# A change to a kernel

A Trainium2 kernel in Tile for eight cores. Each change is traced through the code before it is run; then its result is given, and at the end why.

## The inputs

From the reference program:

~~~python
kernel_name = 'mk_macaron_d1_jaxref_r8_cf4d0b'
~~~

The reference program's inputs, by name, type and shape, before any split over the cores:

~~~text
L0_attn_x: bfloat16 [32, 256, 128]
L0_attn_Wq: bfloat16 [128, 256]
L0_attn_Wk: bfloat16 [128, 256]
L0_attn_Wv: bfloat16 [128, 128]
L0_attn_Wo: bfloat16 [128, 128]
L0_ffn_W1: bfloat16 [128, 512]
L0_ffn_b1: bfloat16 [512]
L0_ffn_A1: bfloat16 [3, 128, 8]
L0_ffn_B1: bfloat16 [3, 8, 512]
L0_ffn_R1: bfloat16 [128, 3]
L0_ffn_W2: bfloat16 [512, 128]
L0_ffn_b2: bfloat16 [128]
L0_ffn_A2: bfloat16 [3, 512, 8]
L0_ffn_B2: bfloat16 [3, 8, 128]
L0_ffn_R2: bfloat16 [512, 3]
~~~

## The kernel

This version passes the check below. Lines that stand in the diff are not repeated here, as marked.

~~~python
from contextlib import ExitStack
import concourse.bass as bass
from concourse import mybir
from concourse.libnrt import (
    PhysicalAddress,
    get_dma_mask_from_physical,
    logical_to_physical_core_id,
)
ACT = mybir.ActivationFunctionType
ALU = mybir.AluOpType
AX = mybir.AxisListType
F32 = mybir.dt.float32
BF16 = mybir.dt.bfloat16
NB = 4
EPS_LN = 1e-5
# ... lines 16 to 310 stand in the diff
                            src = logical_to_physical_core_id(arm.logical + r, 0)
                            inc += bin(get_dma_mask_from_physical(src, p0)).count("1")
                        cc.wait_inc(cc.sems[b], inc, acquire=[recv[:, b]])
                        nc.sync.dma_start(out=outv[:, 0, b], in_=xo[b][:])
                        nc.sync.dma_start(out=outv[:, 1:8, b], in_=recv[:, b, 1:8])
                    else:
                        cc.remote_dma(
                            recv[:, b, rank],
                            xo[b][:],
                            remote_sem=cc.sems[b],
                            pid=dst.pnc,
# ... lines 322 to 343 stand in the diff
~~~

## The check

Each version is built for the chip and then run in the instruction-level simulator with its race detector on. The run must end, and the outputs must be finite and agree with the reference within bounds. A version can fail by a data race, a semaphore race, a deadlock, NaN or inf, wrong values, a read of memory that it has not written, or a refusal by the build. The simulator fills memory that was never written with NaN and refuses most reads of bytes that still belong to an earlier tile. Tile gives a tile its slot at its first write; tiles of one tag take their slots in the order in which the code first writes them, while other ready work may be reordered; a deadlock over slots is found when the kernel is built.

## Change 1, to the kernel above

~~~diff
--- before.py
+++ after.py
@@ -16,295 +16,518 @@
 EPS_Z = 1e-12
 def input_shard_spec():
     return {"L0_attn_x": (("core_a", "core_b", "hbm"), None, None)}
-def interleave(*streams):
-    live = [[g, n, 0] for g, n in streams]
-    while live:
-        live.sort(key=lambda s: (s[2] + 0.5) / s[1])
-        s = live[0]
+LAT = {"PE": 220, "ACT": 150, "DVE": 130, "POOL": 150, "SP": 0}
+class Task:
+    def __init__(self, gen, prio, t=0.0):
+        self.gen, self.prio, self.t = gen, prio, t
+        self.end = t
+        self.eng = None
+        self.req = None
+class Flow:
+    def __init__(self, slots, weight):
+        self.free, self.ev, self.tasks = {}, {}, []
+        self.slots, self.count, self.weight = slots, {}, weight
+        self.cur = None
+    def add(self, gen, prio, t=0.0):
+        task = Task(gen, prio, t)
+        self.tasks.append(task)
+    def post(self, key, extra=0.0):
+        self.ev[key] = self.cur.t + extra
+    def rel(self, tag, n):
+        self.ev[(tag, n)] = self.cur.t
+    def _next(self, task, val=None):
+        self.cur = task
         try:
-            next(s[0])
-            s[2] += 1
+            task.req = task.gen.send(val)
         except StopIteration:
-            live.remove(s)
-def chain(*gens):
-    for g in gens:
-        yield from g
+            self.tasks.remove(task)
+    def _start(self, task):
+        kind, arg = task.req
+        if kind == "wait":
+            return (max(task.t, self.ev[arg]), None) if arg in self.ev else None
+        if kind == "get":
+            n = self.count.get(arg, 0)
+            if n < self.slots[arg]:
+                return task.t, n
+            old = (arg, n - self.slots[arg])
+            return (max(task.t, self.ev[old]), n) if old in self.ev else None
+        best = None
+        for e, d in arg.items():
+            ready = task.t - (LAT[e] - 60 if task.eng == e and e in ("DVE", "POOL") else 0)
+            if task.eng == e == "PE":
+                ready = task.t - 200
+            at = max(ready, self.free.get(e, 0.0))
+            if best is None or at + d < best[2]:
+                best = (at, e, at + d)
+        return best[0], best[1]
+    def run(self):
+        for task in list(self.tasks):
+            self._next(task)
+        while self.tasks:
+            pick = None
+            for task in list(self.tasks):
+                while task in self.tasks and task.req[0] == "wait" and task.req[1] in self.ev:
+                    t = self.ev[task.req[1]]
+                    if t > task.t:
+                        task.t, task.eng = t, None
+                    self._next(task)
+                if task not in self.tasks:
+                    continue
+                got = self._start(task)
+                if got is None:
+                    continue
+                key = (got[0] + self.weight * task.prio, task.prio)
+                if pick is None or key < pick[0]:
+                    pick = (key, task, got)
+            assert pick is not None, [t.req for t in self.tasks]
+            _, task, (at, val) = pick
+            kind, arg = task.req
+            if kind == "get":
+                self.count[arg] = val + 1
+                if at > task.t:
+                    task.t, task.eng = at, None
+            else:
+                task.end = at + arg[val]
+                self.free[val] = task.end
+                task.t = task.end + LAT[val]
+                task.eng = val
+            self._next(task, val)
+def op(**durs):
+    return ("op", durs)
+def get(tag):
+    return ("get", tag)
+def wait(*key):
+    return ("wait", key)
 def kernel(tc, ins, outs):
     nc = tc.nc
     out = outs[0]
     x_in = ins["L0_attn_x"]
     with ExitStack() as st:
         cst = st.enter_context(tc.tile_pool(name="cst", bufs=1))
-        act = st.enter_context(tc.tile_pool(name="act", bufs=1))
-        wrk = st.enter_context(tc.tile_pool(name="wrk", bufs=3))
+        per = st.enter_context(tc.tile_pool(name="per", bufs=1))
         apool = st.enter_context(tc.tile_pool(name="apool", bufs=8))
         psS = st.enter_context(tc.tile_pool(name="psS", bufs=2, space=bass.MemoryType.PSUM))
-        psF = st.enter_context(tc.tile_pool(name="psF", bufs=2, space=bass.MemoryType.PSUM))
-        psA = st.enter_context(tc.tile_pool(name="psA", bufs=1, space=bass.MemoryType.PSUM))
+        psH = st.enter_context(tc.tile_pool(name="psH", bufs=2, space=bass.MemoryType.PSUM))
+        psM = st.enter_context(tc.tile_pool(name="psM", bufs=4, space=bass.MemoryType.PSUM))
         psY = st.enter_context(tc.tile_pool(name="psY", bufs=1, space=bass.MemoryType.PSUM))
-        def from_S(dt=F32):
-            return psS.tile([128, 1024], dt, name="S", tag="S")
-        def from_F(dt=F32):
-            return psF.tile([128, 512], dt, name="fm", tag="fm")
-        def from_A(dt=F32):
-            return psA.tile([128, 512], dt, name="am", tag="am")
-        nc.scalar.preload_act_table_set("natural_log_exp_and_others")
-        idn = cst.tile([128, 128], BF16, name="idn")
-        nc.gpsimd.memset(idn[:], 1.0)
-        nc.gpsimd.affine_select(idn[:], idn[:], pattern=[[1, 128]], compare_op=ALU.is_equal, fill=0.0, base=0, channel_multiplier=-1)
-        epsl = cst.tile([128, 1], F32, name="epsl")
-        nc.vector.memset(epsl[:], EPS_LN)
-        b1z = cst.tile([128, 512], BF16, name="b1z")
-        nc.vector.memset(b1z[:], 0.0)
-        b2z = cst.tile([128, 128], BF16, name="b2z")
-        nc.vector.memset(b2z[:], 0.0)
-        NZ = 6
-        zgs = cst.tile([128, NZ, 2, 128], BF16, name="zgs")
-        nc.vector.memset(zgs[:, :, :, 24:128], 0.0)
-        nc.vector.memset(zgs[:, :, :, 24:25], 1.0)
+        def tile_S():
+            return psS.tile([128, 1024], F32, name="S", tag="S")
+        def tile_H():
+            return psH.tile([128, 512], F32, name="H", tag="H")
+        def tile_M(dt):
+            return psM.tile([128, 256 if dt == BF16 else 128], dt, name="M", tag="M")
+        flow = Flow({"S": 2, "H": 2, "M": 4, "Y": 1, "A": 8}, 150.0)
         xb = [cst.tile([128, 2, 128], BF16, name=f"xb{b}") for b in range(NB)]
         def load_x(b):
             nc.sync.dma_start(out=xb[b][:], in_=x_in[b].rearrange("(p j) d -> p j d", j=2))
+        raw1 = cst.tile([128, 27], BF16, name="raw1")
+        raww1 = cst.tile([128, 512], BF16, name="raww1")
+        rawqk = cst.tile([128, 512], BF16, name="rawqk")
+        rawv = cst.tile([128, 128], BF16, name="rawv")
         ra1 = cst.tile([128, 27], BF16, name="ra1")
         w1 = cst.tile([128, 512], BF16, name="w1")
         ra2 = cst.tile([128, 4, 27], BF16, name="ra2")
         w2 = cst.tile([128, 4, 128], BF16, name="w2")
-        wq = cst.tile([128, 256], BF16, name="wq")
-        wk = cst.tile([128, 256], BF16, name="wk")
+        wqk = cst.tile([128, 512], BF16, name="wqk")
         wv = cst.tile([128, 128], BF16, name="wv")
         wo = cst.tile([128, 128], BF16, name="wo")
+        b1z = cst.tile([128, 512], BF16, name="b1z")
+        b2z = cst.tile([128, 128], BF16, name="b2z")
         load_x(0)
-        nc.scalar.dma_start(out=ra1[:, 0:3], in_=ins["L0_ffn_R1"][:, :])
-        nc.scalar.dma_start(
-            out=ra1[:, 3:27].rearrange("d (e r) -> d e r", e=3),
+        nc.scalar.dma_start(out=raw1[:, 0:3], in_=ins["L0_ffn_R1"][:, :])
+        nc.sync.dma_start(
+            out=raw1[:, 3:27].rearrange("d (e r) -> d e r", e=3),
             in_=ins["L0_ffn_A1"][:, :, :].rearrange("e d r -> d e r"),
         )
+        nc.scalar.preload_act_table_set("natural_log_exp_and_others")
+        nc.sync.dma_start(out=raww1[:], in_=ins["L0_ffn_W1"][:, :])
         load_x(1)
-        nc.scalar.dma_start(out=w1[:], in_=ins["L0_ffn_W1"][:, :])
+        epsl = cst.tile([128, 1], F32, name="epsl")
+        nc.vector.memset(epsl[:], EPS_LN)
+        idn = cst.tile([128, 128], BF16, name="idn")
+        nc.gpsimd.memset(idn[:], 1.0)
+        nc.gpsimd.affine_select(idn[:], idn[:], pattern=[[1, 128]], compare_op=ALU.is_equal, fill=0.0, base=0, channel_multiplier=-1)
+        nc.vector.memset(b1z[:], 0.0)
+        nc.vector.memset(b2z[:], 0.0)
         nc.sync.dma_start(out=b1z[0:24, :], in_=ins["L0_ffn_B1"][:, :, :].rearrange("e r h -> (e r) h"))
         nc.sync.dma_start(out=b1z[24:25, :], in_=ins["L0_ffn_b1"][:].rearrange("(o h) -> o h", o=1))
-        nc.scalar.dma_start(out=ra2[:, :, 0:3], in_=ins["L0_ffn_R2"][:, :].rearrange("(c p) e -> p c e", p=128))
+        nc.sync.dma_start(out=ra2[:, :, 0:3], in_=ins["L0_ffn_R2"][:, :].rearrange("(c p) e -> p c e", p=128))
         for e in range(3):
             nc.sync.dma_start(
                 out=ra2[:, :, 3 + 8 * e : 11 + 8 * e],
                 in_=ins["L0_ffn_A2"][e].rearrange("(c p) r -> p c r", p=128),
             )
-        nc.scalar.dma_start(out=w2[:], in_=ins["L0_ffn_W2"][:, :].rearrange("(c p) d -> p c d", p=128))
+        nc.sync.dma_start(out=w2[:], in_=ins["L0_ffn_W2"][:, :].rearrange("(c p) d -> p c d", p=128))
         nc.sync.dma_start(out=b2z[0:24, :], in_=ins["L0_ffn_B2"][:, :, :].rearrange("e r h -> (e r) h"))
         nc.sync.dma_start(out=b2z[24:25, :], in_=ins["L0_ffn_b2"][:].rearrange("(o h) -> o h", o=1))
-        for t, n in ((wk, "Wk"), (wq, "Wq"), (wv, "Wv"), (wo, "Wo")):
-            nc.sync.dma_start(out=t[:], in_=ins["L0_attn_" + n][:, :])
+        nc.sync.dma_start(out=rawqk[:, 0:256], in_=ins["L0_attn_Wq"][:, :])
+        nc.sync.dma_start(out=rawqk[:, 256:512], in_=ins["L0_attn_Wk"][:, :])
+        nc.sync.dma_start(out=rawv[:], in_=ins["L0_attn_Wv"][:, :])
         load_x(2)
         load_x(3)
+        nc.sync.dma_start(out=wo[:], in_=ins["L0_attn_Wo"][:, :])
+        NZ = 2 * NB
+        zgs = cst.tile([128, NZ, 2, 128], BF16, name="zgs")
+        nc.vector.memset(zgs[:, 0:2, :, 24:128], 0.0)
+        cmat = cst.tile([128, 128], BF16, name="cmat")
+        nc.vector.tensor_scalar(cmat[:], idn[:], -1.0 / 128.0, None, ALU.add)
+        hm = cst.tile([128, 8], F32, name="hm")
+        nc.gpsimd.memset(hm[:], 1.0)
+        nc.gpsimd.affine_select(hm[:], hm[:], pattern=[[-16, 8]], compare_op=ALU.is_ge, fill=0.0, base=0, channel_multiplier=1)
+        nc.gpsimd.affine_select(hm[:], hm[:], pattern=[[16, 8]], compare_op=ALU.is_ge, fill=0.0, base=15, channel_multiplier=-1)
         qz = [cst.tile([128, 2, 8, 256], BF16, name=f"qz{k}") for k in range(2)]
-        nc.gpsimd.memset(qz[0][:], 0.0)
         tri = cst.tile([128, 256], BF16, name="tri")
         nc.gpsimd.memset(tri[:], 1.0)
         nc.gpsimd.affine_select(tri[:], tri[:], pattern=[[1, 256]], compare_op=ALU.is_ge, fill=0.0, base=0, channel_multiplier=-1)
         vaug = [cst.tile([128, 2, 16, 9], BF16, name=f"vaug{k}") for k in range(2)]
         for k in range(2):
             nc.gpsimd.memset(vaug[k][:], 1.0)
+        nc.gpsimd.memset(zgs[:, 2:NZ, :, 24:128], 0.0)
         nc.gpsimd.memset(qz[1][:], 0.0)
-        def layernorm_T(src, ps):
-            stt = wrk.tile([128, 2, 6], F32, name="stt")
-            mv = wrk.tile([128, 2, 2], F32, name="mv")
-            rs = wrk.tile([128, 2], F32, name="rs")
-            xn = wrk.tile([128, 2, 128], BF16, name="xn")
-            for t in range(2):
-                nc.vector.bn_stats(stt[:, t, :], src(t))
-            for t in range(2):
-                nc.vector.bn_aggr(mv[:, t, :], stt[:, t, :])
-            nc.scalar.activation(rs[:], mv[:, :, 1], ACT.Ln, bias=epsl[:], scale=1.0)
-            nc.scalar.activation(rs[:], rs[:], ACT.Exp, scale=-0.5)
-            for t in range(2):
-                nc.vector.tensor_scalar(xn[:, t, :], src(t), mv[:, t, 0:1], rs[:, t : t + 1], ALU.subtract, ALU.mult)
-            tp = ps(BF16)
-            for t in range(2):
-                nc.tensor.transpose(tp[:, 128 * t : 128 * t + 128], xn[:, t, :], idn[:])
-            return tp
-        zslot = [0]
-        def gates(g, ps):
-            mx = wrk.tile([128, 2], F32, name="mx")
-            ee = wrk.tile([128, 2, 3], F32, name="ee")
-            sm = wrk.tile([128, 2], F32, name="sm")
-            rc = wrk.tile([128, 2], F32, name="rc")
-            nc.vector.reduce_max(mx[:], g[:, :, 0:3], axis=AX.X)
-            nc.vector.tensor_tensor(ee[:], g[:, :, 0:3], mx[:].unsqueeze(2).to_broadcast([128, 2, 3]), ALU.subtract)
-            nc.scalar.activation(ee[:], ee[:], ACT.Exp)
-            yield
-            nc.vector.reduce_sum(sm[:], ee[:], axis=AX.X)
-            nc.vector.reciprocal(rc[:], sm[:])
-            nc.vector.scalar_tensor_tensor(ee[:], ee[:], 0.125, rc[:].unsqueeze(2).to_broadcast([128, 2, 3]), ALU.mult, ALU.mult)
-            zg = zgs[:, zslot[0] % NZ]
-            zslot[0] += 1
-            nc.vector.tensor_tensor(
-                zg[:, :, 0:24].rearrange("p t (e r) -> p t e r", e=3),
-                g[:, :, 3:27].rearrange("p t (e r) -> p t e r", e=3),
-                ee[:].unsqueeze(3).to_broadcast([128, 2, 3, 8]),
-                ALU.mult,
-            )
-            yield
-            tp = ps(BF16)
-            for t in range(2):
-                nc.tensor.transpose(tp[:, 128 * t : 128 * t + 128], zg[:, t, :], idn[:])
-            zt = wrk.tile([128, 256], BF16, name="zt")
-            nc.vector.tensor_copy(zt[:], tp[:, 0:256])
-            yield
-            return zt
         def mm(o, lhsT, rhs, start, stop):
             nc.tensor.matmul(o, lhsT=lhsT, rhs=rhs, start=start, stop=stop, skip_group_check=True)
-        FFN_STEPS = 12
-        def ffn(src, res, dst, ps):
-            tp = layernorm_T(lambda t: src[:, t, :], ps)
-            yield
-            xnT = wrk.tile([128, 256], BF16, name="xnT")
-            nc.vector.tensor_copy(xnT[:], tp[:, 0:256])
-            gp = ps()
-            g = gp[:, 0:64].rearrange("p (t c) -> p t c", c=32)
-            for t in range(2):
-                mm(g[:, t, 0:27], xnT[:, 128 * t : 128 * t + 128], ra1[:], True, True)
-            yield
-            zt = yield from gates(g, ps)
-            h = wrk.tile([128, 4, 256], BF16, name="h")
-            for c2 in range(2):
-                hp = ps()
-                for k in range(2):
-                    c = 2 * c2 + k
-                    o = hp[:, 256 * k : 256 * k + 256]
-                    mm(o, w1[:, 128 * c : 128 * c + 128], xnT[:], k == 0, False)
-                for k in range(2):
-                    c = 2 * c2 + k
-                    o = hp[:, 256 * k : 256 * k + 256]
-                    mm(o, b1z[:, 128 * c : 128 * c + 128], zt[:], False, k == 1)
-                nc.scalar.activation(h[:, 2 * c2 : 2 * c2 + 2, :].rearrange("p a b -> p (a b)"), hp[:, 0:512], ACT.Relu)
-                yield
-            gp = ps()
-            g = gp[:, 0:64].rearrange("p (t c) -> p t c", c=32)
+        def center(n, parts):
+            i = yield get("H")
+            p = tile_H()
+            src = parts[0][2]
+            yield op(PE=n * 0.83)
+            mm(p[:, 0:n], cmat[:], src, True, True)
+            for dst, (a, b), _, scale in parts:
+                e = yield op(ACT=60 + 0.83 * (b - a), DVE=70 + 1.04 * (b - a))
+                if e == "ACT":
+                    nc.scalar.activation(dst, p[:, a:b], ACT.Copy, scale=scale)
+                else:
+                    nc.vector.tensor_scalar(dst, p[:, a:b], scale, None, ALU.mult)
+            flow.rel("H", i)
+        epsname = {}
+        def stats(key, src, rs, extra):
+            stt = per.tile([128, 2, 6], F32, name=f"stt{key}")
+            mv = per.tile([128, 2, 2], F32, name=f"mv{key}")
+            ln = per.tile([128, 2], F32, name=f"ln{key}")
+            for t in range(2):
+                yield op(DVE=202)
+                nc.vector.bn_stats(stt[:, t, :], src[:, t, :])
+            yield op(DVE=150)
+            for t in range(2):
+                nc.vector.bn_aggr(mv[:, t, :], stt[:, t, :])
+            yield op(ACT=188)
+            nc.scalar.activation(ln[:], mv[:, :, 1], ACT.Ln, bias=epsl[:], scale=1.0)
+            yield op(ACT=95)
+            nc.scalar.activation(rs[:], ln[:], ACT.Exp, scale=-0.5)
+            yield from extra(ln)
+        def gates(key, g, rs, zg):
+            nm = per.tile([128, 2], F32, name=f"nm{key}")
+            nb = per.tile([128, 2], F32, name=f"nb{key}")
+            ee = per.tile([128, 2, 3], F32, name=f"ee{key}")
+            sm = per.tile([128, 2], F32, name=f"sm{key}")
+            rc = per.tile([128, 2], F32, name=f"rc{key}")
+            yield op(DVE=71)
+            nc.vector.reduce_max(nm[:], g[:, :, 0:3], axis=AX.X, negate=True)
+            yield op(DVE=75)
+            nc.vector.tensor_tensor(nb[:], nm[:], rs[:], ALU.mult)
+            yield op(ACT=196)
+            for t in range(2):
+                nc.scalar.activation(
+                    ee[:, t, :], g[:, t, 0:3], ACT.Exp, scale=rs[:, t : t + 1], bias=nb[:, t : t + 1], accum_out=sm[:, t : t + 1]
+                )
+            yield op(DVE=80)
+            nc.vector.reciprocal(rc[:], sm[:])
+            yield op(DVE=240)
+            for t in range(2):
+                nc.vector.scalar_tensor_tensor(
+                    zg[:, t, 0:24].rearrange("p (e r) -> p e r", e=3),
+                    g[:, t, 3:27].rearrange("p (e r) -> p e r", e=3),
+                    rc[:, t : t + 1],
+                    ee[:, t, :].unsqueeze(2).to_broadcast([128, 3, 8]),
+                    ALU.mult,
+                    ALU.mult,
+                )
+        def transposed(key, src0, src1, perm=False):
+            i = yield get("M")
+            tp = tile_M(BF16)
+            yield op(PE=140)
+            nc.tensor.transpose(tp[:, 0:128], src0, idn[:])
+            nc.tensor.transpose(tp[:, 128:256], src1, idn[:])
+            o = per.tile([128, 256], BF16, name=f"tr{key}")
+            e = yield op(DVE=198, ACT=264)
+            if e == "ACT":
+                nc.scalar.copy(o[:], tp[:])
+            else:
+                nc.vector.tensor_copy(o[:], tp[:])
+            flow.rel("M", i)
+            return o
+        def relu(h, c2, hp):
+            e = yield op(ACT=478, DVE=598)
+            o = h[:, 2 * c2 : 2 * c2 + 2, :].rearrange("p a b -> p (a b)")
+            if e == "ACT":
+                nc.scalar.activation(o, hp[:, 0:512], ACT.Relu)
+            else:
+                nc.vector.tensor_scalar(o, hp[:, 0:512], 0.0, None, ALU.max)
+        def ffn(key, n, src, dst, done):
+            rs = per.tile([128, 2], F32, name=f"rs{key}")
+            hr = per.tile([128, 2], F32, name=f"hr{key}")
+            zg = zgs[:, n]
+            def extra(ln):
+                yield op(ACT=95)
+                nc.scalar.activation(zg[:, :, 24], ln[:], ACT.Exp, scale=0.5)
+                flow.post((key, "rs"))
+                yield op(POOL=150)
+                nc.gpsimd.tensor_scalar(hr[:], rs[:], 0.5, None, ALU.mult)
+                flow.post((key, "hr"))
+            flow.add(stats(key, src, rs, extra), flow.cur.prio + 0.1, flow.cur.t)
+            flow._next(flow.tasks[-1])
+            flow.cur = None
+            yield ("wait", "start")
+            xT = yield from transposed(key, src[:, 0, :], src[:, 1, :])
+            i = yield get("M")
+            g = tile_M(F32)[:, 0:64].rearrange("p (t c) -> p t c", c=32)
+            yield op(PE=50)
+            for t in range(2):
+                mm(g[:, t, 0:27], xT[:, 128 * t : 128 * t + 128], ra1[:], True, True)
+            i0 = yield get("H")
+            hp = tile_H()
+            yield op(PE=256)
+            for k in range(2):
+                mm(hp[:, 256 * k : 256 * k + 256], w1[:, 128 * k : 128 * k + 128], xT[:], k == 0, False)
+            yield ("wait", (key, "rs"))
+            yield from gates(key + "a", g, rs, zg)
+            flow.rel("M", i)
+            zt = yield from transposed(key + "z", zg[:, 0, :], zg[:, 1, :])
+            h = per.tile([128, 4, 256], BF16, name=f"h{key}")
+            yield op(PE=256)
+            for k in range(2):
+                mm(hp[:, 256 * k : 256 * k + 256], b1z[:, 128 * k : 128 * k + 128], zt[:], False, k == 1)
+            pe_t = flow.cur.t
+            yield from relu(h, 0, hp)
+            flow.rel("H", i0)
+            t_relu0 = flow.cur.t
+            flow.cur.t, flow.cur.eng = pe_t, "PE"
+            i1 = yield get("H")
+            hp = tile_H()
+            yield op(PE=512)
+            for k in range(2):
+                mm(hp[:, 256 * k : 256 * k + 256], w1[:, 256 + 128 * k : 384 + 128 * k], xT[:], k == 0, False)
+            for k in range(2):
+                mm(hp[:, 256 * k : 256 * k + 256], b1z[:, 256 + 128 * k : 384 + 128 * k], zt[:], False, k == 1)
+            yield from relu(h, 1, hp)
+            flow.rel("H", i1)
+            flow.cur.t = max(flow.cur.t, t_relu0)
+            i = yield get("M")
+            g = tile_M(F32)[:, 0:64].rearrange("p (t c) -> p t c", c=32)
+            yield op(PE=200)
             for t in range(2):
                 for c in range(4):
                     mm(g[:, t, 0:27], h[:, c, 128 * t : 128 * t + 128], ra2[:, c, :], c == 0, c == 3)
-            yield
-            zt = yield from gates(g, ps)
-            op = ps()
-            o = op[:, 0:256].rearrange("p (t c) -> p t c", c=128)
+            i2 = yield get("H")
+            o = tile_H()[:, 0:256].rearrange("p (t c) -> p t c", c=128)
+            yield op(PE=512)
             for t in range(2):
                 for c in range(4):
-                    mm(o[:, t, :], h[:, c, 128 * t : 128 * t + 128], w2[:, c, :], c == 0, False)
-                mm(o[:, t, :], zt[:, 128 * t : 128 * t + 128], b2z[:], False, True)
-            yield
-            nc.vector.scalar_tensor_tensor(dst[:], o, 0.5, res[:], ALU.mult, ALU.add)
-            yield
-        xTs, kTs = {}, {}
-        APRE_STEPS = 4
-        def apre(b, src, ps):
-            tp = layernorm_T(lambda t: src[:, t, :], ps)
-            yield
-            xT = wrk.tile([128, 256], BF16, name="xT")
-            nc.vector.tensor_copy(
-                xT[:].rearrange("d (p j) -> d j p", j=2), tp[:, 0:256].rearrange("d (j p) -> d j p", j=2)
+                    mm(o[:, t, :], h[:, c, 128 * t : 128 * t + 128], w2[:, c, :], c == 0 and t == 0, False)
+            flow.cur.t -= 512
+            yield from gates(key + "b", g, rs, zg)
+            flow.rel("M", i)
+            zt = yield from transposed(key + "y", zg[:, 0, :], zg[:, 1, :])
+            yield op(PE=128)
+            for t in range(2):
+                mm(o[:, t, :], zt[:, 128 * t : 128 * t + 128], b2z[:], False, t == 1)
+            yield ("wait", (key, "hr"))
+            yield op(DVE=420)
+            for t in range(2):
+                nc.vector.scalar_tensor_tensor(dst[:, t, :], o[:, t, :], hr[:, t : t + 1], src[:, t, :], ALU.mult, ALU.add)
+            flow.rel("H", i2)
+            flow.post(done)
+        kTs = {}
+        def copy_any(dst, src, n):
+            e = yield op(ACT=60 + 0.83 * n, DVE=70 + 1.04 * n)
+            if e == "ACT":
+                nc.scalar.copy(dst, src)
+            else:
+                nc.vector.tensor_copy(dst, src)
+        def apre(b, src):
+            key = f"A{b}"
+            rs = per.tile([128, 2], F32, name=f"rs{key}")
+            def none(ln):
+                return
+                yield
+            yield from stats(key, src, rs, none)
+            dg = per.tile([128, 2, 128], BF16, name=f"dg{key}")
+            yield op(DVE=220)
+            for t in range(2):
+                nc.vector.tensor_scalar(dg[:, t, :], idn[:], rs[:, t : t + 1], None, ALU.mult)
+            i = yield get("H")
+            tp = tile_H()
+            yield op(PE=140)
+            for t in range(2):
+                mm(tp[:, 128 * t : 128 * t + 128], src[:, t, :], dg[:, t, :], True, True)
+            xT = per.tile([128, 256], BF16, name=f"xT{key}")
+            yield from copy_any(
+                xT[:].rearrange("d (p j) -> d j p", j=2), tp[:, 0:256].rearrange("d (j p) -> d j p", j=2), 256
             )
-            qp = ps()
+            flow.rel("H", i)
+            i = yield get("H")
+            qp = tile_H()
+            yield op(PE=256)
             for hf in range(2):
-                mm(qp[:, 256 * hf : 256 * hf + 256], wq[:, 128 * hf : 128 * hf + 128], xT[:], True, True)
-            qT = wrk.tile([128, 2, 256], BF16, name="qT")
-            nc.vector.tensor_copy(qT[:].rearrange("p a b -> p (a b)"), qp[:, 0:512])
+                mm(qp[:, 256 * hf : 256 * hf + 256], wqk[:, 128 * hf : 128 * hf + 128], xT[:], True, True)
+            t_x = flow.cur.t
+            qT = per.tile([128, 2, 256], BF16, name=f"qT{key}")
+            if b >= 2:
+                yield wait("Sdone", b - 2)
+            yield from copy_any(qT[:].rearrange("p a b -> p (a b)"), qp[:, 0:512], 512)
+            flow.rel("H", i)
+            t_q = flow.cur.t
             z = qz[b % 2]
-            for h in range(8):
-                nc.sync.dma_start(out=z[16 * h : 16 * h + 16, :, h, :], in_=qT[16 * h : 16 * h + 16, :, :])
-            yield
-            kp = ps()
+            def fill():
+                if b == 0:
+                    for hf in range(2):
+                        for h2 in range(4):
+                            yield op(DVE=260)
+                            for h in (2 * h2, 2 * h2 + 1):
+                                nc.vector.tensor_scalar(z[:, hf, h, :], qT[:, hf, :], hm[:, h : h + 1], None, ALU.mult)
+                            flow.post(("q", b, hf, h2 // 2))
+                else:
+                    for h in range(8):
+                        yield op(SP=550)
+                        nc.sync.dma_start(out=z[16 * h : 16 * h + 16, :, h, :], in_=qT[16 * h : 16 * h + 16, :, :])
+                    for hf in range(2):
+                        for h2 in range(2):
+                            flow.post(("q", b, hf, h2), 2000)
+            me = flow.cur
+            flow.add(fill(), me.prio, t_q)
+            flow._next(flow.tasks[-1])
+            flow.cur = me
+            me.t, me.eng = t_x, None
+            i = yield get("H")
+            kp = tile_H()
+            yield op(PE=256)
             for hf in range(2):
-                mm(kp[:, 256 * hf : 256 * hf + 256], wk[:, 128 * hf : 128 * hf + 128], xT[:], True, True)
-            kT = wrk.tile([128, 2, 256], BF16, name="kT")
-            nc.scalar.copy(kT[:].rearrange("p a b -> p (a b)"), kp[:, 0:512])
+                mm(kp[:, 256 * hf : 256 * hf + 256], wqk[:, 256 + 128 * hf : 384 + 128 * hf], xT[:], True, True)
+            kT = per.tile([128, 2, 256], BF16, name=f"kT{key}")
+            yield from copy_any(kT[:].rearrange("p a b -> p (a b)"), kp[:, 0:512], 512)
             kTs[b] = kT
-            yield
-            vp = ps()
+            flow.rel("H", i)
+            flow.post(("k", b))
+            i = yield get("H")
+            vp = tile_H()
+            yield op(PE=128)
             for kb in range(2):
                 mm(vp[:, 128 * kb : 128 * kb + 128], xT[:, 128 * kb : 128 * kb + 128], wv[:], True, True)
-            nc.vector.tensor_copy(
+            if b >= 2:
+                yield wait("AVdone", b - 2)
+            yield from copy_any(
                 vaug[b % 2][:, :, :, 0:8].rearrange("p k h e -> p (k h) e"),
                 vp[:, 0:256].rearrange("p (kh e) -> p kh e", e=8),
+                256,
             )
-            yield
-        AMAIN_STEPS = 10
-        def amain(b, x1b, x2b):
-            kT, z, va = kTs[b], qz[b % 2], vaug[b % 2]
+            flow.rel("H", i)
+            flow.post(("v", b))
+        TILES = ((0, 0, 0), (0, 0, 1), (1, 0, 0), (0, 1, 0), (0, 1, 1), (1, 1, 0))
+        As = {}
+        def squares(b):
+            yield wait("k", b)
+            kT, z = kTs[b], qz[b % 2]
+            for n, (kb, hf, g4) in enumerate(TILES):
+                yield wait("q", b, hf, g4 if kb == 0 else 1)
+                i = yield get("S")
+                S = tile_S()
+                yield op(PE=530)
+                for s in range(2):
+                    o = S[:, 512 * s : 512 * s + 512]
+                    if kb == 0:
+                        h0 = 4 * g4 + 2 * s
+                        mm(o, kT[:, hf, 0:128], z[:, hf, h0 : h0 + 2, :], True, True)
+                    else:
+                        mm(o, kT[:, hf, 128:256], z[:, hf, 4 * s : 4 * s + 4, 128:256], True, True)
+                t_pe = flow.cur.t
+                if n == 5:
+                    flow.post(("Sdone", b))
+                me = flow.cur
+                flow.add(square(b, n, S, i), me.prio, t_pe)
+                flow._next(flow.tasks[-1])
+                flow.cur = me
+                me.eng = "PE"
+        def square(b, n, S, i):
+            kb, hf, g4 = TILES[n]
+            ia = yield get("A")
+            A = apool.tile([128, 1024], BF16, name="A")
+            yield op(ACT=904)
+            nc.scalar.activation(A[:], S[:], ACT.Square, scale=0.25, bias=1.0)
+            flow.rel("S", i)
+            nh = 8 if kb else 4
+            yield op(POOL=1033 if kb else 579)
+            dg = A[:].rearrange("p (h c) -> p h c", h=nh)[:, :, 0:128]
+            nc.gpsimd.affine_select(dg, dg, pattern=[[0, nh], [1, 128]], compare_op=ALU.is_ge, fill=0.0, base=0, channel_multiplier=-1)
+            As[b, n] = (A, ia)
+            flow.post(("A", b, n))
+        def finish(b, x1b, x2b):
+            key = f"Y{b}"
+            va = vaug[b % 2]
             vf = va[:].rearrange("p k h e -> p k (h e)")
+            yield wait("v", b)
+            yield wait("A", b, 0)
+            iy = yield get("Y")
             yp = psY.tile([128, 512], F32, name="yp", tag="yp")
             y = yp[:, 0:288].rearrange("p (t c) -> p t c", c=144)
+            yield op(PE=220)
             mm(y[:, 0, :], tri[:, 0:128], vf[:, 0, :], True, False)
             mm(y[:, 1, :], tri[:, 128:256], vf[:, 0, :], False, False)
             mm(y[:, 1, :], tri[:, 0:128], vf[:, 1, :], False, False)
-            pend = []
-            def av(last):
-                kind, hf, h0, A = pend.pop(0)
-                for i in range(4 if kind == 0 else 8):
-                    hd = 8 * hf + h0 + i
-                    o = [y[:, t, 9 * hd : 9 * hd + 9] for t in range(2)]
-                    if kind == 0:
+            for n, (kb, hf, g4) in enumerate(TILES):
+                yield wait("A", b, n)
+                A, ia = As[b, n]
+                yield op(PE=200)
+                for i in range(8 if kb else 4):
+                    hd = 8 * hf + 4 * g4 + i
+                    if kb == 0:
                         for t in range(2):
-                            mm(o[t], A[:, 256 * i + 128 * t : 256 * i + 128 * t + 128], va[:, 0, hd, :], False, False)
+                            mm(y[:, t, 9 * hd : 9 * hd + 9], A[:, 256 * i + 128 * t : 256 * i + 128 * t + 128], va[:, 0, hd, :], False, False)
                     else:
-                        mm(o[1], A[:, 128 * i : 128 * i + 128], va[:, 1, hd, :], False, last and i == 7)
-            for kind, hf, h0 in ((0, 0, 0), (0, 0, 4), (1, 0, 0), (0, 1, 0), (0, 1, 4), (1, 1, 0)):
-                S = from_S()
-                for s in range(2):
-                    if kind == 0:
-                        mm(S[:, 512 * s : 512 * s + 512], kT[:, hf, 0:128], z[:, hf, h0 + 2 * s : h0 + 2 * s + 2, :], True, True)
-                    else:
-                        mm(S[:, 512 * s : 512 * s + 512], kT[:, hf, 128:256], z[:, hf, 4 * s : 4 * s + 4, 128:256], True, True)
-                A = apool.tile([128, 1024], BF16, name="A")
-                nc.scalar.activation(A[:], S[:], ACT.Square, scale=0.25, bias=1.0)
-                n = 4 if kind == 0 else 8
-                dg = A[:].rearrange("p (h c) -> p h c", h=n)[:, :, 0:128]
-                nc.gpsimd.affine_select(dg, dg, pattern=[[0, n], [1, 128]], compare_op=ALU.is_ge, fill=0.0, base=0, channel_multiplier=-1)
-                pend.append((kind, hf, h0, A))
-                yield
-                if len(pend) > 2:
-                    av(False)
-            while pend:
-                av(len(pend) == 1)
-            yield
+                        mm(y[:, 1, 9 * hd : 9 * hd + 9], A[:, 128 * i : 128 * i + 128], va[:, 1, hd, :], False, n == 5 and i == 7)
+                flow.rel("A", ia)
+            flow.post(("AVdone", b))
             y4 = y.rearrange("p t (h e) -> p t h e", e=9)
-            rd = wrk.tile([128, 2, 16], F32, name="rd")
+            rd = per.tile([128, 2, 16], F32, name=f"rd{key}")
+            yn = per.tile([128, 2, 128], BF16, name=f"yn{key}")
+            yield op(DVE=98)
             nc.vector.tensor_scalar(rd[:], y4[:, :, :, 8], 2.0 * EPS_Z, None, ALU.add)
+            yield op(DVE=269)
             nc.vector.reciprocal(rd[:], rd[:])
-            yn = wrk.tile([128, 2, 128], BF16, name="yn")
+            yield op(DVE=335)
             nc.vector.tensor_tensor(
                 yn[:].rearrange("p t (h e) -> p (t h) e", e=8),
                 yp[:, 0:288].rearrange("p (th e) -> p th e", e=9)[:, :, 0:8],
                 rd[:].rearrange("p t h -> p (t h)").unsqueeze(2).to_broadcast([128, 32, 8]),
                 ALU.mult,
             )
-            yield
-            tp = from_A(BF16)
-            for t in range(2):
-                nc.tensor.transpose(tp[:, 128 * t : 128 * t + 128], yn[:, t, :], idn[:])
-            yT = wrk.tile([128, 256], BF16, name="yT")
-            nc.scalar.copy(yT[:], tp[:, 0:256])
-            yield
-            op = from_A()
+            flow.rel("Y", iy)
+            yT = yield from transposed(key, yn[:, 0, :], yn[:, 1, :])
+            i = yield get("H")
+            o = tile_H()
             yv = yT[:].rearrange("f (p j) -> f j p", j=2)
+            yield op(PE=128)
             for j in range(2):
-                mm(op[:, 128 * j : 128 * j + 128], yv[:, j, :], wo[:], True, True)
+                mm(o[:, 128 * j : 128 * j + 128], yv[:, j, :], wo[:], True, True)
+            yield op(DVE=331)
             nc.vector.tensor_tensor(
-                x2b[:].rearrange("p t c -> p (t c)"), op[:, 0:256], x1b[:].rearrange("p t c -> p (t c)"), ALU.add
+                x2b[:].rearrange("p t c -> p (t c)"), o[:, 0:256], x1b[:].rearrange("p t c -> p (t c)"), ALU.add
             )
-            yield
-        x1 = [act.tile([128, 2, 128], F32, name=f"x1_{b}") for b in range(NB)]
-        x2 = [act.tile([128, 2, 128], F32, name=f"x2_{b}") for b in range(NB)]
-        xo = [act.tile([128, 2, 128], BF16, name=f"xo_{b}") for b in range(NB)]
-        recv = act.tile([128, NB, 8, 2, 128], BF16, name="recv")
+            flow.rel("H", i)
+            flow.post(("x2", b))
+        x1 = [per.tile([128, 2, 128], BF16, name=f"x1_{b}") for b in range(NB)]
+        x2 = [per.tile([128, 2, 128], BF16, name=f"x2_{b}") for b in range(NB)]
+        xo = [per.tile([128, 2, 128], BF16, name=f"xo_{b}") for b in range(NB)]
+        recv = per.tile([128, NB, 8, 2, 128], BF16, name="recv")
         outv = out.rearrange("(r b) (p j) d -> p r b j d", r=8, j=2)
         with tc.collective(replica_groups=[list(range(8))], shared_outs=[recv[:]], sems=NB) as cc:
+            state = {"first": True}
             def ship(b):
                 for arm in tc.SwitchCoreId([mybir.EngineType.Pool, mybir.EngineType.SP], n=128):
                     rank = arm.logical % 8
                     p0 = logical_to_physical_core_id(arm.logical - rank, 0)
                     dst = PhysicalAddress.from_phys(p0)
                     if rank == 0:
-                        if b == 0:
+                        if state["first"]:
                             cc.wait_entry_barrier(synchronizes=[recv[:]])
                         inc = 0
                         for r in range(1, 8):
@@ -322,22 +545,35 @@
                             routing_id=dst.rid,
                             dma_engine_mask=get_dma_mask_from_physical(int(arm), p0),
                         )
-            def f1(b, ps):
-                return (ffn(xb[b], xb[b], x1[b], ps), FFN_STEPS)
-            def f2(b, ps):
-                return (ffn(x2[b], x2[b], xo[b], ps), FFN_STEPS)
-            def ap(b, ps):
-                return (apre(b, x1[b], ps), APRE_STEPS)
-            def am(b):
-                return (amain(b, x1[b], x2[b]), AMAIN_STEPS)
-            interleave(f1(0, from_F), f1(1, from_S))
-            interleave(ap(0, from_A))
-            interleave(am(0), f1(2, from_F), ap(1, from_A))
-            interleave(am(1), f1(3, from_F), ap(2, from_A))
-            interleave(am(2), f2(0, from_F), ap(3, from_A))
-            interleave(am(3), f2(1, from_F))
-            ship(0)
-            ship(1)
-            interleave(f2(2, from_F), f2(3, from_S))
-            ship(2)
-            ship(3)
+                state["first"] = False
+            def first(b):
+                yield from ffn(f"F{b}", b, xb[b], x1[b], ("x1", b))
+            def second(b):
+                yield wait("x1", b)
+                yield from apre(b, x1[b])
+            def third(b):
+                yield wait("x2", b)
+                yield from ffn(f"G{b}", NB + b, x2[b], xo[b], ("xo", b))
+            def send(b):
+                yield wait("xo", b)
+                yield wait("A", NB - 1, 5)
+                yield op(POOL=600)
+                ship(b)
+            flow.ev["start"] = 0.0
+            flow.add(center(27, ((ra1[:, 0:3], (0, 3), raw1[:], 1.0), (ra1[:, 3:27], (3, 27), raw1[:], 0.125))), -3, 2500)
+            flow.add(center(512, ((w1[:], (0, 512), raww1[:], 1.0),)), -2, 3200)
+            for b in range(NB):
+                flow.add(first(b), b, 2000)
+            flow.add(center(512, ((wqk[:], (0, 512), rawqk[:], 1.0),)), -1, 7500)
+            flow.add(center(128, ((wv[:], (0, 128), rawv[:], 1.0),)), -1, 7600)
+            def scale2():
+                yield op(POOL=200)
+                nc.gpsimd.tensor_scalar(ra2[:, :, 3:27], ra2[:, :, 3:27], 0.125, None, ALU.mult)
+            flow.add(scale2(), -1, 6000)
+            for b in range(NB):
+                flow.add(second(b), b)
+                flow.add(squares(b), b + 0.5)
+                flow.add(finish(b, x1[b], x2[b]), b + 0.4)
+                flow.add(third(b), 5 + b)
+                flow.add(send(b), 20 + b)
+            flow.run()
~~~

### Trace

1. Hunks in order.
 - `interleave`/`chain` become `Task`/`Flow`, a build-time list scheduler that fixes the emission order.
 - Pools: `act` and `wrk` become `per` (bufs 1, unique names). PSUM becomes S (2 × 4 KiB), H (2 × 2 KiB), M (4 × 512 B) and Y (2 KiB).
 - Weights: new raw tiles, `cmat`, `center`, a `scale2` on `ra2`, and a merged `wqk`.
 - `zgs` grows to 8 entries. `hm` is new, and the memset of `qz[0]` is gone.
 - LayerNorm is folded away: `stats`, `gates`, `transposed`, `ffn`, `apre`.
 - Attention splits into `squares`, `square` and `finish`. `x1`/`x2` become BF16.
 - `ship` now uses `state["first"]`, and `send` tasks drive it.

2. Flow mechanics. `_next` sends into a generator and stores its request. Nested `_next(flow.tasks[-1])` primes only the new child, after which `flow.cur` is restored or the parent yields. `("wait", "start")` is met by `flow.ev["start"] = 0.0`, and `if t > task.t` keeps t at 2000. Keys match: `done` is `("x1", b)`, and `wait("x1", b)` yields the same tuple. The mechanics close.

3. PSUM space. S is 2 × 4096 = 8192 bytes, H 4096, Y 2048. `tile_M` gives 256 BF16 or 128 F32, 512 bytes either way, so four take 2048. The total is 16384 bytes, exactly 8 banks. If each M tile were padded to a whole bank, the sum would be 4 + 2 + 4 + 1 = 11 and the build would refuse. The printed lines do not show the allocator's granularity for this pool. The equal sizes for both dtypes and the exact fit point to four quarter-bank slots. This remains the main open risk.

4. If M slots share a bank, is accumulation still sound? The Trainium skill's PSUM page says a first matmul clears the written bits of the whole bank in its quadrants. M holds only transposes, one-shot matmuls, and the second gate product, whose `c == 0` to `c == 3` run is emitted in one op, t=0 finishing before t=1. A clear from another slot hurts only if put between those matmuls, and PE order follows emission unless ready work is moved. Long-lived groups (`hp`, `o`, `yp`) sit in full banks. The same page makes two engines in one bank and quadrant a collision.

5. H groups. For `o`, only `c == 0 and t == 0` starts. At t=1, c=0 the columns' bits are clear, so it overwrites; `b2z` then adds at both t. `hp` likewise starts only at k=0. Correct.

6. Algebra. `cmat` is I − 1/128, with entries 127/128 and −1/128, both exact in bf16. Centring the weights removes the mean. Logits get `scale=rs` and bias −max·rs, and rs is positive, so the max is right. Low-rank terms stay unscaled by rs, and `zg[:, :, 24]` is exp(0.5·ln(var+eps)) = 1/rs, which multiplies the bias row. Thus h is the true h over rs. The second stage uses rs in the gate and `hr` = rs/2 at the end. The 0.125 sits in `ra1` (center) and in `ra2` (scale2). Values agree.

7. Does `ra1` precede its first reader in emission? Center has prio −3 and t 2500, so its get and PE op have key 2050. PE ends at 2522, copies are ready near 2744 with key about 2294, and the second copy's key is about 2500. F0's transpose runs at 2000, its copy at 2360 at the earliest, and its gate matmul has key near 2690. `ra1` comes first.

8. Same for `w1`: center key 2900, PE booked 3200 to 3625, copy ready 3845 with key 3545. F0's `w1` matmul cannot start before PE is free at 3625, so its key is at least 3625. The copy goes first, by 80 model units, if an engine is free by about 3925. Early DVE and ACT bookings are short (202, 188), so the margin appears to hold.

9. `wqk` (key 7350), `wv` (7450) and `scale2` (5850). F0 must pass two gates and two relus before x1, past 10000 in the model, and `apre` starts after that. `ra2` is read only after the second relu, past 7300. These hold.

10. `qz[0]` without a memset: for b=0 `fill` writes `z[:, hf, h, :]` on all 128 partitions for all 8 heads and both halves. `hm` is 1 where 16h ≤ p ≤ 16h+15, so off-block rows become 0. At b=2 DMAs overwrite only the blocks. Every byte is written.

11. But `flow.post(("q", b, hf, h2 // 2))` fires after heads 0,1 already, while tile 0 reads heads 0 to 3. Could `squares(0)` emit before heads 2,3? Say t_x = 0. qT copy ends at 485 on ACT, so t_q is 635. Fill ops run at 635–895 and 955–1215. kT's copy follows on ACT to 970, and `("k", 0)` is at 1120. Squares' key is at least 1195, above the second fill's 955.

12. For heads 4 to 7: the third op runs 1275–1535 and posts at 1665; the fourth has key 1595, squares 1740. Fill's next op is ready 60 after DVE frees; prio-1 tasks start 150 behind in key, so they cannot slip in. Only `apre`'s v copy has the same prio: it is ready near 1468, where ACT is cheaper and likely free. Later posts repeat the pattern. Fragile, yet the order holds in this trace.

13. Slots. Each `get` waits for the release of the tile `slots` earlier, and releases follow the last access in emission, so live tiles stay within bufs. An `ffn` holding H drops its gate's M before asking for another. Four first-stage tasks fit four M slots. No cycle found.

14. Operands. Pool ops (`hr`, `ra2`, `affine_select`) touch SBUF only. `stats` reads BF16 in SBUF. `apre` replaces the transpose with `src` against diag(rs), both BF16, F32 out. DVE ops have one PSUM tensor input each; the `yp` product pairs PSUM with `rd` in SBUF.

15. `ship`: `state["first"]` flips after all arms are emitted, so rank 0 takes the entry barrier once, in the first ship. Each b keeps its own `cc.sems[b]`. Sends wait for `("xo", b)`, so `xo[b]` is written first.

16. BF16 `x1`/`x2` round the residual to 8 significant bits, as the output already does. That error should stay inside bounds.

17. Weighing: no certain fault follows from the printed lines. A refusal over PSUM space ranks first among the possible ones, then an early read of `qz[0]`, then an M-bank conflict. The riskiest new access is `squares` reading `z` after a half-group post; `yield op(DVE=260)` with the lower key of `fill` closes it. The forecast is a pass, with real doubt over step 3.

Verdict before the run: it passes the check (chance of passing: 64 in 100).

### Result

The version was refused by the build.

~~~text
ValueError: Not enough space for pool "psM" with 8 kb per partition, max_allocated=0 in MemoryType.PSUM. There was 2 banks left
Pool allocated at kernel.py:142
~~~

## Trying a fix

Step 3 named it: each M slot is padded to a bank, so `psM` asks for 4 × 2 KiB, the 8 kb; `psS` and `psH` leave the 2 banks. `psY` needs one, so M gets one, and no M holder may then wait for H.

~~~diff
--- before.py
+++ after.py
@@ -109,5 +109,5 @@
         psS = st.enter_context(tc.tile_pool(name="psS", bufs=2, space=bass.MemoryType.PSUM))
         psH = st.enter_context(tc.tile_pool(name="psH", bufs=2, space=bass.MemoryType.PSUM))
-        psM = st.enter_context(tc.tile_pool(name="psM", bufs=4, space=bass.MemoryType.PSUM))
+        psM = st.enter_context(tc.tile_pool(name="psM", bufs=1, space=bass.MemoryType.PSUM))
         psY = st.enter_context(tc.tile_pool(name="psY", bufs=1, space=bass.MemoryType.PSUM))
         def tile_S():
@@ -117,5 +117,5 @@
         def tile_M(dt):
             return psM.tile([128, 256 if dt == BF16 else 128], dt, name="M", tag="M")
-        flow = Flow({"S": 2, "H": 2, "M": 4, "Y": 1, "A": 8}, 150.0)
+        flow = Flow({"S": 2, "H": 2, "M": 1, "Y": 1, "A": 8}, 150.0)
         xb = [cst.tile([128, 2, 128], BF16, name=f"xb{b}") for b in range(NB)]
         def load_x(b):
@@ -285,4 +285,7 @@
             for t in range(2):
                 mm(g[:, t, 0:27], xT[:, 128 * t : 128 * t + 128], ra1[:], True, True)
+            yield ("wait", (key, "rs"))
+            yield from gates(key + "a", g, rs, zg)
+            flow.rel("M", i)
             i0 = yield get("H")
             hp = tile_H()
@@ -290,7 +293,4 @@
             for k in range(2):
                 mm(hp[:, 256 * k : 256 * k + 256], w1[:, 128 * k : 128 * k + 128], xT[:], k == 0, False)
-            yield ("wait", (key, "rs"))
-            yield from gates(key + "a", g, rs, zg)
-            flow.rel("M", i)
             zt = yield from transposed(key + "z", zg[:, 0, :], zg[:, 1, :])
             h = per.tile([128, 4, 256], BF16, name=f"h{key}")
@@ -313,4 +313,5 @@
             flow.rel("H", i1)
             flow.cur.t = max(flow.cur.t, t_relu0)
+            i2 = yield get("H")
             i = yield get("M")
             g = tile_M(F32)[:, 0:64].rearrange("p (t c) -> p t c", c=32)
@@ -319,5 +320,4 @@
                 for c in range(4):
                     mm(g[:, t, 0:27], h[:, c, 128 * t : 128 * t + 128], ra2[:, c, :], c == 0, c == 3)
-            i2 = yield get("H")
             o = tile_H()[:, 0:256].rearrange("p (t c) -> p t c", c=128)
             yield op(PE=512)
@@ -386,5 +386,6 @@
                             for h in (2 * h2, 2 * h2 + 1):
                                 nc.vector.tensor_scalar(z[:, hf, h, :], qT[:, hf, :], hm[:, h : h + 1], None, ALU.mult)
-                            flow.post(("q", b, hf, h2 // 2))
+                            if h2 % 2:
+                                flow.post(("q", b, hf, h2 // 2))
                 else:
                     for h in range(8):
~~~

PSUM comes to 4 + 2 + 1 + 1 = 8 banks. H may be held while M is awaited, never the reverse, so that cycle is gone. The `w1` read moves later, away from its centring. One M slot retimes the model, so `q` is posted only after all four heads. Left are the model-timed orders of `wqk` and `wv`, and `apre` holding H while it waits for `Sdone` or `AVdone`. A pass is likelier than not. Chance of passing: 66 in 100.

The patched version passed the check.

The run confirms that one M slot fits PSUM and that the reordered requests let `Flow` finish; it was not run on a chip. The patch cures the refusal. It gives up three of the four M slots, the first two `w1` products placed before the gates, and the earlier `q` posts. The try names only `wqk` and `wv` as orders left to the model's times; the writes of `ra1` and `w1` by `center`, and of `ra2` by `scale2`, are still put before their readers only by those times too. No run tested the `q` hunk alone, so the need for it is not proven, nor is the need for moving the H requests.

## Why change 1 failed

The rule that decides is Tile's documented one: a PSUM slot is padded up to whole banks of 2 KiB, however small its tile. Before the change every slot was already a whole number of banks: `psS` took 4, `psF` 2, `psA` 1 and `psY` 1, in all 8, so counting bytes and counting banks gave the same sum.

On a chip. The build refuses this version, so no program exists and nothing reaches a chip.

The trace in hindsight. Step 3 went wrong. It formed the right sum and then set it aside because "The equal sizes for both dtypes and the exact fit point to four quarter-bank slots". That took the author's intention for the allocator's behaviour. The documented padding to one bank settles the matter before any run.

Step 4 built on the same premise: with padded slots no two M slots share a bank, and in the patched version there is only one M slot. Step 13 leaned on it too: "Four first-stage tasks fit four M slots" does not carry over to one slot, where a task that holds M while it asks for H can wait on a task that holds H and asks for M. The patched version removes that order of requests.

Step 17 carried the error of step 3 into its forecast of a pass, though it ranked a refusal over PSUM space first among the risks. Its second risk was an early read of `qz[0]`: the failing version was never simulated, and the patched version posts `q` only after all four heads of a group.

To carry over. When a change adds or resizes PSUM pools in Tile, count each slot as whole 2 KiB banks times `bufs` and compare the sum with 8; a sum in bytes that fits exactly proves nothing when tiles are smaller than a bank.
